# A change to a kernel

A Trainium2 kernel in raw Bass. Each change is traced through the code before it is run; then its result is given, and at the end why.

## The inputs

From the reference program:

~~~python
kernel_name = 'mk_gnn_resnorm_d4_gnn_r8_7e25ef'
~~~

The reference program's inputs, by name, type and shape:

~~~text
x: float32 [6250, 64]
src: int32 [206250]
dst: int32 [206250]
edge_attr_32: float32 [206250, 32]
edge_weight: float32 [206250]
edge_weight_n2: float32 [206250]
L0_gnn_W_low: float32 [64, 64]
L0_gnn_W_high: float32 [64, 64]
L0_gnn_W_mlp: float32 [64, 64]
L0_gnn_av_low: float32 [64, 1]
L0_gnn_av_high: float32 [64, 1]
L0_gnn_av_mlp: float32 [64, 1]
L0_gnn_att_vec: float32 [3, 3]
L1_gnn_u: float32 [16, 1]
L1_gnn_W1: float32 [97, 128]
L1_gnn_b1: float32 [128]
L1_gnn_W2: float32 [128, 64]
L1_gnn_b2: float32 [64]
L2_gnn_g: float32 [64, 256]
L2_gnn_mu: float32 [4, 2]
L2_gnn_sigma: float32 [4, 2]
L2_gnn_root: float32 [64, 64]
L2_gnn_bias: float32 [64]
L3_gnn_W1: float32 [64, 160]
L3_gnn_b1: float32 [64]
L3_gnn_W2: float32 [64, 64]
L3_gnn_b2: float32 [64]
L3_gnn_w_ih: float32 [192, 64]
L3_gnn_w_hh: float32 [192, 64]
L3_gnn_b_ih: float32 [192]
L3_gnn_b_hh: float32 [192]
~~~

## The kernel

This version passes the check below. Parts that the changes do not touch are left out, as marked.

~~~python
import concourse.bass as bass
from concourse import mybir
from contextlib import ExitStack
P = 128
CB = 32
BE = P * CB
SC = 10
SR = P * SC
NR = 4
SUB = 7
D = 64
F = 32
RW = F + 4
AT_DST, AT_LOW, AT_HIGH, AT_SRC = F, F + 1, F + 2, F + 3
HID = 128
W = 128
# ... lines 17 to 35 left out
    z.n, z.e, z.NBK, z.EP = n, e, blocks, blocks * BE
    z.NT, z.NP, z.NB = tiles, tiles * P, tiles // TB
# ... lines 38 to 46 left out
def at(g, size=1):
    return bass.ds(g * size, size)
# ... lines 49 to 64 left out
    def sb(name, shape, dt=fp32):
        return ctx.enter_context(nc.sbuf_tensor(name, shape, dt))
    def ps(name, shape, dt=fp32):
        return ctx.enter_context(nc.psum_tensor(name, shape, dt))
    def sem(name):
        return nc.alloc_semaphore(name)
    return sb, ps, sem
def setup(nc, z, k, a):
    NBK = z.NBK
    with ExitStack() as ctx:
        sb, ps, sem = make(nc, ctx)
# ... lines 76 to 103 left out
        x_in = sem("x_in")
# ... lines 105 to 118 left out
            def _(act):
                act.dma_start(src_g[:, :], a["src_rows"].rearrange("(g e) -> g e", g=NBK)).then_inc(rows_loaded, 16)
                act.dma_start(dst_i[:, :], a["dst_pc"]).then_inc(dst_loaded, 16)
                act.wait_ge(lo_ready, 1)
                act.dma_start(a["lo_d"], lo_b[:, :]).then_inc(lo_out, 16)
                act.wait_ge(lo_out, 16)
# ... lines 125 to 196 left out
def placing(nc, z, k, a):
    NT, NBK, HC = z.NT, z.NBK, CB // 2
    BK = 8
    with ExitStack() as ctx:
        sb, ps, sem = make(nc, ctx)
        row = [sb(f"row{j}", [P, CB, RW]) for j in range(3)]
# ... lines 203 to 216 left out
        grid = [sb(f"grid{j}", [P, NT, RW]) for j in range(3)]
        dst_f = sb("dst_f", [P, NT])
        drel = [sb(f"drel{j}", [P, NT]) for j in range(3)]
# ... lines 220 to 233 left out
        row_in = [sem(f"row_in{j}") for j in range(3)]
        rows_out = [sem(f"rows_out{j}") for j in range(3)]
        lo_in = sem("lo_in")
        grid_in = [sem(f"grid_in{j}") for j in range(3)]
# ... lines 238 to 241 left out
            sem(n) for n in ("hot_ready", "lo_hot_ready", "cum_ready", "upto_ready", "found_ready", "found_read",
                             "sec_ready", "tot_ready", "place_ready", "val_ready", "hot16_ready", "sub_done", "grid_used",
                             "drel_ready", "deg_ready", "ones16_set", "placing_starts"))
        NS = NT // SUB
        gv = a["pay_d"][0:z.grid_rows, :].rearrange("(b l s) w -> b l (s w)", l=P, s=NT)
# ... lines 247 to 253 left out
        with nc.Block() as block:
            @block.sync
            def _(sp):
                def load_grid(b, i, j):
                    sp.wait_ge(rows_out[j], i * (CB * 16) + CB * 16)
                    sp.sem_inc(starts, 1)
                    sp.wait_ge(grid_used, b + 1)
                    sp.sem_inc(starts, 1)
                    sp.dma_start(grid[j][:, :, :].rearrange("p s w -> p (s w)"),
                                 gv[at(b)].rearrange("b l w -> (b l) w")).then_inc(grid_in[j], 16)
# ... lines 264 to 279 left out
            def _(pool):
                def stage(b, i, j):
                    pool.wait_ge(filled[j], i * 32 + 32)
                    pool.wait_ge(row_in[j], i * 16 + 16)
                    pool.wait_ge(place_ready, b + 1)
                    pool.sem_inc(k.pool_steps, 1)
                    for c in range(CB):
                        pool.indirect_dma_start(a["pay_d"][:, :], bass.IndirectOffsetOnAxis(ap=place[j][:, c:c + 1], axis=0),
                                                row[j][:, c, :], None).then_inc(rows_out[j], 16)
                over_thirds(pool, NBK, stage)
            @block.scalar
            def _(act):
                sc = nc.scalar
                def keep(b, i, j):
                    act.wait_ge(drel_ready, b + 1)
                    act.dma_start(a["drel_d"][at(b)].rearrange("b p s -> (b p) s"), drel[j][:, :]).then_inc(drel_out[j], 16)
                    act.wait_ge(deg_ready, b + 1)
                    act.dma_start(a["deg_w_d"][at(b), :], deg_w[j][:, :]).then_inc(deg_out[j], 16)
                def mark(b, i, j):
                    for u in range(NS):
                        act.wait_ge(val_ready, b * NS + (u + 1))
                        sc.activation(hot16[u % 2][:, :], onehot[u % 2][:, :, :].rearrange("p s w -> p (s w)"),
                                      ACT.Copy).then_inc(hot16_ready, 1)
# ... lines 303 to 318 left out
            def _(pe):
                mm = nc.tensor.matmul
# ... lines 321 to 373 left out
            def _(dve):
# ... lines 375 to 392 left out
                def ranks(b):
                    for h in range(2):
                        part = slice(h * HC, (h + 1) * HC)
# ... lines 396 to 491 left out
def over_rounds(eng, z, k, body):
    thirds = z.NBK // 3
    rounds = n_rounds(eng, k)
# ... lines 495 to 502 left out
def over_triples(eng, z, k, prepare, finish):
    thirds = z.NBK // 3
    rounds = n_rounds(eng, k)
# ... lines 506 to 514 left out
def n_rounds(eng, k):
    return eng.value_load(k.counts_i[0:1, 0:1], min_val=1, max_val=NR)
# ... lines 517 to 522 left out
def layer0_rest(nc, z, k, a):
    NBK = z.NBK
    with ExitStack() as ctx:
        sb, ps, sem = make(nc, ctx)
        row = [sb(f"r0_row{j}", [P, SC, RW]) for j in range(3)]
# ... lines 528 to 546 left out
        row_in = [sem(f"r0_row_in{j}") for j in range(3)]
        x_in = [sem(f"r0_x_in{j}") for j in range(3)]
# ... lines 549 to 551 left out
        with nc.Block() as block:
            @block.sync
            def _(sp):
                sp.dma_start(deg_w[:, :], a["deg_w_d"].rearrange("(a g) w -> a (g w)", a=1)).then_inc(deg_in, 16)
                def body(n, m, b, j, r):
                    sp.wait_ge(free, n + 1)
                    sp.sem_inc(k.sync_steps, 1)
                    sp.dma_start(row[j][:, :, :].rearrange("p c w -> p (c w)"),
                                 sv[bass.ds(b * NR + r, 1)].rearrange("k p w -> (k p) w")).then_inc(row_in[j], 16)
                    sp.dma_start(zv[at(b)], a["none"]).then_inc(cleared, 16)
                    sp.dma_start(dv[at(b)], a["far"]).then_inc(cleared, 16)
                over_rounds(sp, z, k, body)
                sp.dma_start(a["drel_d"][NR * NBK].rearrange("p s -> (p s)"), a["far"][0, 0:P * z.NT]).then_inc(cleared, 16)
                rounds = n_rounds(sp, k)
# ... lines 566 to 571 left out
            def _(pool):
                def body(n, m, b, j, r):
                    pool.wait_ge(row_in[j], m * 16 + 16)
                    pool.sem_inc(k.pool_steps, 1)
                    for c in range(SC):
                        pool.indirect_dma_start(xs[j][:, c, :], None, a["x"][:, :],
                                                bass.IndirectOffsetOnAxis(ap=row[j][:, c, AT_SRC:AT_SRC + 1].bitcast(i32), axis=0)
                                                ).then_inc(x_in[j], 16)
                over_rounds(pool, z, k, body)
            @block.scalar
            def _(act):
                count = n_windows(act, k)
                def body(n, m, b, j, r):
                    before = windows_before(act, z, k, m)
                    with act.Fori(0, count) as w:
                        act.wait_ge(onehot_ready[j], before + m + w + 1)
                        nc.scalar.activation(hot16[j][:, :], onehot[j][:, :, :].rearrange("p c w -> p (c w)"),
                                             ACT.Copy).then_inc(hot16_ready[j], 1)
                over_rounds(act, z, k, body)
            @block.tensor
            def _(pe):
                mm = nc.tensor.matmul
# ... lines 594 to 685 left out
def layer0_nodes(nc, z, k, a):
    with ExitStack() as ctx:
        sb, ps, sem = make(nc, ctx)
# ... lines 689 to 705 left out
        consts_in, x_in, staged, mm, relu, feats, sig, logit, expd, eps_in, eps_out, done = (
# ... lines 707 to 811 left out
        sb, ps, sem = make(nc, ctx)
# ... lines 813 to 822 left out
    NT = z.NT
    with ExitStack() as ctx:
        sb, ps, sem = make(nc, ctx)
# ... lines 826 to 836 left out
            def _(pe):
                nc.tensor.matmul(below[:, :], k.after[:, :], k.cnt_sec[:, :], start=True, stop=True).then_inc(sums, 1)
                nc.tensor.matmul(total[:, :], k.ones[:, :], k.cnt_sec[:, :], start=True, stop=True).then_inc(sums, 1)
            @block.gpsimd
            def _(pool):
                pool.iota(steps_i[:, :], pattern=[[4096, z.pairs]], base=3 * 2048, channel_multiplier=0).then_inc(iotas, 1)
                pool.iota(trash_i[:, :], pattern=[[P, 3 * SC]], base=z.SR4, channel_multiplier=1).then_inc(iotas, 1)
# ... lines 844 to 874 left out
def layer1_scatter(nc, z, k, a):
    NT = z.NT
    with ExitStack() as ctx:
        sb, ps, sem = make(nc, ctx)
        row = [sb(f"s_row{j}", [P, SC, RW]) for j in range(3)]
        place = [sb(f"s_place{j}", [P, SC], i32) for j in range(3)]
        nothing = sb("s_nothing", [P, 4 * RW])
# ... lines 882 to 889 left out
        ident_b = sb("s_ident_b", [P, P], bf16)
# ... lines 891 to 897 left out
        turned = ps("s_turned", [P, 2, 1024], bf16)
        cum = ps("s_cum", [P, 512])
        found = ps("s_found", [P, 512])
        row_in = [sem(f"s_row_in{j}") for j in range(3)]
# ... lines 902 to 908 left out
        with nc.Block() as block:
# ... lines 910 to 921 left out
                def body(n, m, b, j, r):
                    sp.wait_ge(rows_out[j], m * (SC * 16) + 16)
                    sp.sem_inc(k.sync_steps, 1)
                    sp.dma_start(row[j][:, :, :].rearrange("p c w -> p (c w)"),
                                 sv[bass.ds(b * NR + r, 1)].rearrange("k p w -> (k p) w")).then_inc(row_in[j], 16)
                over_rounds(sp, z, k, body)
            @block.gpsimd
            def _(pool):
# ... lines 930 to 936 left out
                def body(n, m, b, j, r):
                    pool.wait_ge(place_ready, n + 1)
                    pool.sem_inc(k.pool_steps, 1)
                    for c in range(SC):
                        pool.indirect_dma_start(a["sorted_d"][:, :], bass.IndirectOffsetOnAxis(ap=place[j][:, c:c + 1], axis=0),
                                                row[j][:, c, :], None).then_inc(rows_out[j], 16)
                over_rounds(pool, z, k, body)
                rounds = pool.value_load(k.counts_i[0:1, 0:1], min_val=1, max_val=NR)
# ... lines 945 to 948 left out
            def _(act):
                sc = nc.scalar
                def body(n, m, b, j, r):
                    act.wait_ge(keys_ready, n + 1)
                    sc.activation(keys[:, :, :], key[:, :].unsqueeze(2).to_broadcast([P, SC, P]), ACT.Copy).then_inc(bc_in, 1)
                    act.wait_ge(turned_ready, n + 1)
                    sc.activation(lo_hot[:, 0:8 * P], turned[:, 0, :], ACT.Copy).then_inc(lo_hot_ready, 1)
                    sc.activation(lo_hot[:, 8 * P:SC * P], turned[:, 1, 0:2 * P], ACT.Copy).then_inc(lo_hot_ready, 1)
                over_rounds(act, z, k, body)
            @block.tensor
            def _(pe):
                mm = nc.tensor.matmul
# ... lines 961 to 1033 left out
def layer1_scan(nc, z, k, a):
    TU = 4
    S = TU * P
    with ExitStack() as ctx:
        sb, ps, sem = make(nc, ctx)
# ... lines 1039 to 1052 left out
        laid, key_laid, turned, keys_ready, same_ready, cut_ready, scanned, back_ready, st_ready, starts = (
            sem(n) for n in ("laid_out", "key_laid_out", "turned", "keys_ready", "same_ready", "cut_ready", "scanned", "back_ready", "st_ready", "store_starts"))
        with nc.Block() as block:
            @block.sync
            def _(sp):
                pairs = scan_pairs(sp, z, k)
                def step(j, b):
                    wait(sp, laid, j - 1)
                    wait(sp, key_laid, j - 1)
                    sp.sem_inc(starts, 1)
                    for q in range(4):
                        sp.dma_start(ld[b][:, q, :], quarter(a["sorted_d"], z, pairs, q, j)).then_inc(ld_in[b], 16)
                over_pairs(sp, pairs, step)
# ... lines 1066 to 1146 left out
            def _(dve):
                v = nc.vector
                def step(j, b):
# ... lines 1150 to 1153 left out
                    first = isinstance(j, int) and j == 0
# ... lines 1155 to 1161 left out
def layer1_nodes(nc, z, k, a):
    Z = 3 * F + 2
    with ExitStack() as ctx:
        sb, ps, sem = make(nc, ctx)
# ... lines 1166 to 1190 left out
        with nc.Block() as block:
            @block.sync
            def _(sp):
                sp.dma_start(w1[0:Z - 1, :], a["L1_gnn_W1"]).then_inc(consts_in, 16)
                sp.dma_start(w1[Z - 1:Z, :], a["L1_gnn_b1"].rearrange("(a h) -> a h", a=1)).then_inc(consts_in, 16)
                sp.dma_start(w2[:, :], a["L1_gnn_W2"]).then_inc(consts_in, 16)
                sp.dma_start(b2[:, :], a["L1_gnn_b2"].rearrange("(a h) -> a h", a=1).to_broadcast([P, D])).then_inc(consts_in, 16)
                sp.dma_start(u[:, :], a["L1_gnn_u"][0:1, :].to_broadcast([P, 1])).then_inc(consts_in, 16)
                pairs = scan_pairs(sp, z, k)
                for q in range(3):
                    sp.dma_start(edge[:, q, :], quarter(a["scan_d"], z, pairs, q + 1, -1)[P - 1:P, 3 * 2 * F:4 * 2 * F]
                                 .to_broadcast([P, 2 * F])).then_inc(edge_in, 16)
            @block.gpsimd
            def _(pool):
                for t in range(z.NT):
                    pool.indirect_dma_start(ends[:, t, :], None, a["scan_d"][:, :],
                                            bass.IndirectOffsetOnAxis(ap=k.end_i[:, t:t + 1], axis=0)).then_inc(ends_in, 16)
            @block.vector
            def _(dve):
# ... lines 1210 to 1228 left out
                def features(b):
# ... lines 1230 to 1233 left out
                    for q in range(4):
                        part = ends[:, at(b, TB), :] if q == 3 else edge[:, q, :].unsqueeze(1).to_broadcast([P, TB, 2 * F])
# ... lines 1236 to 1294 left out
        sb, ps, sem = make(nc, ctx)
# ... lines 1296 to 1304 left out
def layer2_tables(nc, z, k, a):
    with ExitStack() as ctx:
        sb, ps, sem = make(nc, ctx)
# ... lines 1308 to 1319 left out
        with nc.Block() as block:
            @block.sync
            def _(sp):
                sp.dma_start(mu[:, :, :], a["L2_gnn_mu"].unsqueeze(0).to_broadcast([P, 4, 2])).then_inc(consts_in, 16)
                sp.dma_start(sigma[:, :, :], a["L2_gnn_sigma"].unsqueeze(0).to_broadcast([P, 4, 2])).then_inc(consts_in, 16)
                sp.wait_ge(xg_ready, 2)
                sp.dma_start(a["xg_d"].rearrange("(t p) w -> p t w", p=P), xg[:, :, :]).then_inc(xg_out, 16)
                sp.wait_ge(xg_out, 16)
            @block.gpsimd
            def _(pool):
                pool.tensor_copy(xg[:, :, 0:D], k.x[:, :].rearrange("p (t d) -> p t d", d=D)).then_inc(xg_ready, 1)
            @block.scalar
            def _(act):
# ... lines 1333 to 1336 left out
                def keep(b, s):
                    source = left[b % 2] if s else scaled[b % 2][:, :, :, :].rearrange("p t k d -> p (t k d)")
                    nc.scalar.activation(k.y[s][:, b * TB:(b + 1) * TB, :].rearrange("p t w -> p (t w)"), source[:, :],
                                         ACT.Copy).then_inc(part_ready, 1)
# ... lines 1341 to 1348 left out
            def _(dve):
# ... lines 1350 to 1382 left out
                def rest(b, s, source):
                    part = k.y[s][:, b * TB:(b + 1) * TB, :].rearrange("p t w -> p (t w)")
                    dve.wait_ge(part_ready, 3 * b + s + 1)
                    v.tensor_tensor(left[b % 2][:, :], source, part, ALU.subtract).then_inc(left_ready, 1)
# ... lines 1387 to 1394 left out
def layer2_edges(nc, z, k, a):
    NBK, NT = z.NBK, z.NT
    NS = NT // SUB
    with ExitStack() as ctx:
        sb, ps, sem = make(nc, ctx)
        row = [sb(f"g_row{j}", [P, SC, RW]) for j in range(3)]
        xs = [sb(f"g_x{j}", [P, SC, D + 4]) for j in range(3)]
        drel = [sb(f"g_drel{j}", [P, NT]) for j in range(3)]
        val = sb("g_val", [P, SC, 4, D])
        hot = [sb(f"g_hot{u}", [P, SUB, W], bf16) for u in range(NS)]
# ... lines 1405 to 1409 left out
        win_s = ps("g_win_s", [P, 2, 512])
        row_in = [sem(f"g_row_in{j}") for j in range(3)]
        drel_in = [sem(f"g_drel_in{j}") for j in range(3)]
# ... lines 1413 to 1418 stand in the diff
            def _(sp):
                def load_drel(n, j):
                    sp.dma_start(drel[j][:, :], a["drel_d"][at(n)].rearrange("n p s -> (n p) s")).then_inc(drel_in[j], 16)
                def body(n, m, b, j, r):
                    sp.wait_ge(free, n + 1)
                    sp.sem_inc(k.sync_steps, 1)
                    load_drel(n, j)
                    sp.dma_start(row[j][:, :, :].rearrange("p c w -> p (c w)"),
                                 sv[bass.ds(b * NR + r, 1)].rearrange("k p w -> (k p) w")).then_inc(row_in[j], 16)
                over_rounds(sp, z, k, body)
                rounds = n_rounds(sp, k)
                sp.wait_ge(free, rounds * NBK + 1)
                sp.sem_inc(k.sync_steps, 1)
                load_drel(rounds * NBK, 0)
            @block.gpsimd
            def _(pool):
                def body(n, m, b, j, r):
                    pool.wait_ge(row_in[j], m * 16 + 16)
                    pool.sem_inc(k.pool_steps, 1)
                    for c in range(SC):
# ... lines 1439 to 1441 left out
                        pool.indirect_dma_start(xs[j][:, c, :], None, a["xg_d"][:, :],
                                                bass.IndirectOffsetOnAxis(ap=row[j][:, c, AT_SRC:AT_SRC + 1].bitcast(i32), axis=0)
                                                ).then_inc(x_in[j], 16)
                over_rounds(pool, z, k, body)
            @block.tensor
            def _(pe):
                mm = nc.tensor.matmul
                count = n_windows(pe, k)
                def body(n, m, b, j, r):
                    before = windows_before(pe, z, k, n)
                    pe.wait_ge(fast_read, n + 1)
                    for u in range(NS):
                        pe.wait_ge(hot_ready, n * NS + (u + 1))
                        for s in range(SUB):
                            t = u * SUB + s
                            for h in range(2):
                                for q in range(3):
# ... lines 1459 to 1464 stand in the diff
                        for c in range(SC):
                            for h in range(2):
                                last = mm(win_s[:, h, 0:WS], val[:, c, 2 * h:2 * h + 2, :].rearrange("p k d -> p (k d)"),
# ... lines 1468 to 1473 stand in the diff
                dve.sem_inc(free, 3)
                dve.sem_inc(fast_read, 1)
                dve.sem_inc(hot_used, NS)
                def hots(n, m, j):
                    dve.wait_ge(drel_in[j], m * 16 + 16)
                    for u in range(NS):
                        dve.wait_ge(hot_used, n * NS + (u + 1))
                        v.tensor_tensor(hot[u][:, :, :], k.iota[:, :].unsqueeze(1).to_broadcast([P, SUB, W]),
                                        drel[j][:, u * SUB:(u + 1) * SUB].unsqueeze(2).to_broadcast([P, SUB, W]),
                                        ALU.is_equal).then_inc(hot_ready, 1)
# ... lines 1484 to 1487 left out
                def second(n, m, b, j):
                    dve.wait_ge(row_in[j], m * 16 + 16)
# ... lines 1490 to 1493 left out
                    dve.wait_ge(x_in[j], m * (SC * 16) + SC * 16)
# ... lines 1495 to 1521 left out
def layer2_nodes(nc, z, k, a):
    with ExitStack() as ctx:
        sb, ps, sem = make(nc, ctx)
# ... lines 1525 to 1535 left out
        consts_in, staged, turned, xt_ready, mm, products_read, eps_in, eps_out, done = (
# ... lines 1537 to 1539 left out
        with nc.Block() as block:
            @block.sync
            def _(sp):
                gv = a["L2_gnn_g"].rearrange("i (h two d) -> two i h d", h=2, two=2)
                for two in range(2):
                    sp.dma_start(g_w[two * D:(two + 1) * D, :, :], gv[two]).then_inc(consts_in, 16)
                sp.dma_start(root_w[:, :], a["L2_gnn_root"]).then_inc(consts_in, 16)
                sp.dma_start(bias[:, :], a["L2_gnn_bias"].rearrange("(a h) -> a h", a=1).to_broadcast([P, D])).then_inc(consts_in, 16)
# ... lines 1548 to 1586 left out
            def _(dve):
                v = nc.vector
                dve.wait_ge(consts_in, 16 * 4)
                with dve.Fori(0, z.NB) as b:
                    dve.drain()
                    dve.wait_ge(mm, b + 1)
                    part = lambda kk: pb[:, kk, 0:TB * D].rearrange("p (t d) -> p t d", d=D)
# ... lines 1594 to 1612 left out
        sb, ps, sem = make(nc, ctx)
# ... lines 1614 to 1617 left out
def layer3_tables(nc, z, k, a):
    with ExitStack() as ctx:
        sb, ps, sem = make(nc, ctx)
# ... lines 1621 to 1629 left out
        consts_in, staged, turned, xt_ready, products, pq_ready, one_set, zero_out, pq_out = (
# ... lines 1631 to 1637 left out
        with nc.Block() as block:
# ... lines 1639 to 1659 left out
            def _(dve):
# ... lines 1661 to 1665 left out
                for b in range(z.NB):
                    part, q = parts[b % 2], k.pq[:, b * TB:(b + 1) * TB, D:2 * D]
# ... lines 1668 to 1677 left out
                    v.tensor_copy(part[:, :, 2, :], left[:, :, :]).then_inc(parts_ready, 1)
            @block.scalar
            def _(act):
                sc = nc.scalar
                for b in range(z.NB):
                    wait(act, turned, b)
                    sc.activation(xs[:, :], k.x[:, b * TB * D:(b + 1) * TB * D], ACT.Copy).then_inc(staged, 1)
                    act.wait_ge(turned, b + 1)
                    wait(act, products, b)
                    for h, (t0, t1_) in enumerate(halves):
                        sc.activation(xt[0:D, t0 * P:t1_ * P], xt_ps[:, h, 0:(t1_ - t0) * P], ACT.Copy).then_inc(xt_ready, 1)
                    act.wait_ge(products, b + 1)
                    for h, (t0, t1_) in enumerate(halves):
                        sc.activation(k.pq[:, b * TB + t0:b * TB + t1_, :],
                                      pq_ps[:, h, 0:(t1_ - t0) * P].rearrange("p (t d) -> p t d", d=P), ACT.Copy).then_inc(pq_ready, 1)
            @block.tensor
            def _(pe):
                pe.wait_ge(consts_in, 16 * 3)
                pe.wait_ge(one_set, 3)
                for b in range(z.NB):
# ... lines 1698 to 1702 left out
                    last.then_inc(turned, 1)
# ... lines 1704 to 1709 left out
def layer3_edges(nc, z, k, a):
    NBK, NT = z.NBK, z.NT
    NS = NT // SUB
    SA = 4
    SB = SUB - SA
    LAG = 3
# ... lines 1716 to 1731 stand in the diff
        parts = [sb(f"m_parts{u}", [P, SUB, 4 * D], bf16) for u in range(RING)]
# ... lines 1733 to 1751 stand in the diff
                             "m_pre_ready", "m_added", "m_hi_ready", "m_left_ready", "m_mid_ready", "m_lo_ready", "m_hid_used", "m_fast_ready", "m_turned_s", "m_copied_s",
                             "m_pre_s_ready", "m_added_s", "m_hid_s_ready", "m_onehot_ready", "m_win_ready", "m_kept", "m_row_kept"))
        sv = sec_view(z, a)
        gv = a["pay_d"][0:z.grid_rows, :].rearrange("(b l s) w -> b l (s w)", l=P, s=NT)
        with nc.Block() as block:
            @block.sync
            def _(sp):
                sp.wait_ge(consts_set, 1)
                for c in range(SA):
# ... lines 1761 to 1784 stand in the diff
                    pool.wait_ge(row_in[j], m * 16 + 16)
                    pool.sem_inc(k.pool_steps, 1)
                    for c in range(SC):
# ... lines 1788 to 1790 left out
                        pool.indirect_dma_start(ps_x[j][:, c, :], None, a["from_src_d"][:, :],
                                                bass.IndirectOffsetOnAxis(ap=row[j][:, c, AT_SRC:AT_SRC + 1].bitcast(i32), axis=0)
                                                ).then_inc(x_in[j], 16)
                        pool.indirect_dma_start(qs_x[j][:, c, :], None, a["from_dst_d"][:, :],
                                                bass.IndirectOffsetOnAxis(ap=row[j][:, c, AT_DST:AT_DST + 1].bitcast(i32), axis=0)
                                                ).then_inc(x_in[j], 16)
                over_rounds(pool, z, k, body)
            @block.tensor
            def _(pe):
                mm, turn = nc.tensor.matmul, nc.tensor.transpose
                count = n_windows(pe, k)
# ... lines 1802 to 1820 stand in the diff
                        mm(out[:, first * D:(first + size) * D], ea_t[u % 2][0:size * F, o:o + P], w_four[0:size * F, 0:size * D],
# ... lines 1822 to 1832 stand in the diff
                    for s in range(SUB):
                        end = u == NS - 1 and s == SUB - 1
                        def high():
                            return mm(win[:, :], parts[u % RING][:, s, 0:2 * D], hot[u][:, s, :], start=(u == 0 and s == 0), stop=end)
                        def low():
                            return mm(win[:, :], parts[u % RING][:, s, 2 * D:4 * D], hot[u][:, s, :], start=False, stop=False)
# ... lines 1839 to 1845 left out
                def turn_second(n, m, j):
                    pe.wait_ge(row_kept, n + 1)
                    pe.wait_ge(added_s, n + 1)
                    for t in range(3):
                        c = slice(t * SA, min((t + 1) * SA, SC))
                        size = (c.stop - c.start) * F
                        last = turn(pre_s[0:size, 0, t * P:(t + 1) * P], ea_row[:, t * SA * F:t * SA * F + size], k.ident[:, :])
                    last.then_inc(turned_s, 1)
                def before_relu_second(n):
                    pe.wait_ge(copied_s, n * 2 + 2)
                    pe.wait_ge(added_s, n + 1)
                    for t in range(3):
                        size = min((t + 1) * SA, SC) - t * SA
                        o = (t % 2) * SA * D
                        last = mm(pre_s[:, t // 2, o:o + size * D], ea_s[0:size * F, t * P:(t + 1) * P], w_four[0:size * F, 0:size * D],
                                  start=True, stop=True)
# ... lines 1862 to 1868 stand in the diff
                        if u + 1 < NS:
                            turn_in(n, j, u + 1)
                        before_relu(n, j, u)
# ... lines 1872 to 1877 left out
                    with pe.Fori(0, count) as w:
                        pe.wait_ge(hid_s_ready, n + 1)
                        pe.wait_ge(onehot_ready, before + n + w + 1)
                        for c in range(SC):
                            last = mm(win_s[:, :], hid_s[:, c * D:(c + 1) * D], onehot[:, c, :], start=(c == 0), stop=(c == SC - 1))
# ... lines 1883 to 1885 left out
                over_rounds(pe, z, k, body)
            @block.scalar
            def _(act):
                sc = nc.scalar
# ... lines 1890 to 1896 stand in the diff
                def high(n, u):
                    act.wait_ge(added, n * NS + (u + 3))
                    act.wait_ge(hid_used, n * NS + (u + (NS - 1 if u < LAG else NS + 2 - RING)))
                    sc.activation(parts[u % RING][:, :, 0:D], hid[u % 3][:, :].rearrange("p (s d) -> p s d", d=D), ACT.Relu).then_inc(hi_ready, 1)
# ... lines 1901 to 1910 stand in the diff
                    for u in range(NS):
                        if u + 1 < NS:
                            copies(n, u + 1)
                        if u == 1:
                            act.wait_ge(row_in[j], m * 16 + 16)
# ... lines 1916 to 1922 stand in the diff
                            sc.activation(ea_s[0:2 * F, 2 * P:3 * P], pre_s[0:2 * F, 0, 2 * P:3 * P], ACT.Copy).then_inc(copied_s, 1)
                        if u == 5:
                            act.wait_ge(added_s, n + 2)
                            sc.activation(hid_s[:, :], hid_s[:, :], ACT.Relu).then_inc(hid_s_ready, 1)
# ... lines 1927 to 1929 left out
                    middle(n, NS - 1)
                over_rounds(act, z, k, body)
            @block.vector
# ... lines 1933 to 1939 stand in the diff
                dve.sem_inc(fast_ready, 1)
                dve.sem_inc(added_s, 1)
                dve.sem_inc(added, 2)
                def bf_hot(n, j, u):
                    v.tensor_tensor(hot[u][:, :, :], k.iota[:, :].unsqueeze(1).to_broadcast([P, SUB, W]),
                                    drel[j][:, u * SUB:(u + 1) * SUB].unsqueeze(2).to_broadcast([P, SUB, W]),
                                    ALU.is_equal).then_inc(hot_ready, 1)
                def add_src(n, u):
                    dve.wait_ge(pre_ready, n * NS + (u + NS + 2))
                    v.tensor_tensor(hid[u % 3][:, :].rearrange("p (s d) -> p s d", d=D),
                                    pre[u % 2][:, 0:SUB * D].rearrange("p (s d) -> p s d", d=D),
                                    k.pq[:, u * SUB:(u + 1) * SUB, 0:D], ALU.add).then_inc(added, 1)
                def take_high(n, u):
                    dve.wait_ge(hi_ready, n * NS + (u + 1))
                    v.scalar_tensor_tensor(left[u % RING][:, :].rearrange("p (s d) -> p s d", d=D),
                                           hid[u % 3][:, :].rearrange("p (s d) -> p s d", d=D), 0.0,
                                           parts[u % RING][:, :, 0:D], ALU.max, ALU.subtract).then_inc(left_ready, 1)
                def take_middle(n, u):
                    dve.wait_ge(mid_ready, n * NS + (u + 1))
                    v.tensor_tensor(parts[u % RING][:, :, 2 * D:3 * D], left[u % RING][:, :].rearrange("p (s d) -> p s d", d=D),
                                    parts[u % RING][:, :, D:2 * D], ALU.subtract).then_inc(lo_ready, 1)
                def expand():
                    v.tensor_tensor(onehot[:, :, :], k.steps[:, :].unsqueeze(1).to_broadcast([P, SC, WS]),
                                    rel[:, :].unsqueeze(2).to_broadcast([P, SC, WS]), ALU.is_equal)
                    dve.drain().then_inc(onehot_ready, 1)
                def second(n, m, b, j):
                    dve.wait_ge(row_in[j], m * 16 + 16)
                    v.tensor_copy(dst_f[:, :], row[j][:, :, AT_DST].bitcast(i32))
                    v.tensor_scalar(cols[:, :], k.shift[:, :], k.base[0:1, at(b)], float(z.NP), ALU.add, ALU.min)
                    dve.drain()
                    v.tensor_scalar(rel[:, :], dst_f[:, :], k.base[:, at(b)], None, ALU.subtract)
                    dve.drain()
# ... lines 1972 to 1980 stand in the diff
                def body(n, m, b, j, r):
                    before = windows_before(dve, z, k, n)
                    base = dve.value_load(k.base_i[0:1, at(b)], min_val=0, max_val=z.n)
                    nxt, nj = n + 1, (j + 1) % 3
                    for u in range(NS):
# ... lines 1986 to 1990 left out
                        if u == LAG:
                            dve.wait_ge(drel_in[nj], (m + (j == 2)) * 16 + 16)
# ... lines 1993 to 1995 left out
                        else:
                            bf_hot(nxt, nj, u - LAG)
                        if u == 1:
# ... lines 1999 to 2009 stand in the diff
                    take_middle(n, NS - 1)
                    with dve.Fori(0, count) as w:
                        col = dve.value_load(cols[0:1, bass.ds(w, 1)], min_val=0, max_val=z.NP)
# ... lines 2013 to 2018 left out
                    v.tensor_tensor(k.acc0[:, bass.ds(base, W)], win[:, :], k.acc0[:, bass.ds(base, W)], ALU.add).then_inc(fast_ready, 1)
# ... lines 2020 to 2022 left out
def layer3_nodes(nc, z, k, a):
    GT = 4 * D
    with ExitStack() as ctx:
        sb, ps, sem = make(nc, ctx)
# ... lines 2027 to 2043 left out
        (consts_in, ones_set, staged, turned, copied, summed, gates_ready, rz_ready, n_ready, n_done, eps_in, eps_out, done) = (
            sem(n) for n in ("n_consts", "n_ones", "n_staged", "n_turned", "n_copied", "n_summed", "gates_ready", "rz_ready",
                             "n_ready", "n_done", "n_var_ready", "n_std_ready", "x4_ready"))
        halves = ((0, 4), (4, TB))
        with nc.Block() as block:
            @block.sync
            def _(sp):
                sp.dma_start(w2[0:D, :], a["L3_gnn_W2"]).then_inc(consts_in, 16)
                sp.dma_start(w2[D:2 * D, :], a["L3_gnn_W2"]).then_inc(consts_in, 16)
                sp.dma_start(deg[:, :], a["deg_d"].rearrange("(a n) -> a n", a=1)).then_inc(consts_in, 16)
                sp.dma_start(w_ih[0:D, :], a["L3_gnn_w_ih"]).then_inc(consts_in, 16)
                sp.dma_start(w_hh[0:D, :], a["L3_gnn_w_hh"]).then_inc(consts_in, 16)
                sp.dma_start(b2[:, :], a["L3_gnn_b2"].rearrange("(a h) -> a h", a=1)).then_inc(consts_in, 16)
                sp.dma_start(w_ih[D:D + 1, :], a["L3_gnn_b_ih"].rearrange("(a h) -> a h", a=1)).then_inc(consts_in, 16)
                sp.dma_start(w_hh[D:D + 1, :], a["L3_gnn_b_hh"].rearrange("(a h) -> a h", a=1)).then_inc(consts_in, 16)
# ... lines 2059 to 2065 left out
            def _(act):
                sc = nc.scalar
                def stage(b):
                    sc.activation(xs[:, :], k.x[:, at(b, TB * D)], ACT.Copy).then_inc(staged, 1)
                    sc.activation(hs[:, :], k.acc0[:, at(b, TB * P)], ACT.Copy).then_inc(staged, 1)
                    sc.activation(dg[:, :], deg[:, at(b, TB * P)], ACT.Copy).then_inc(staged, 1)
                def copies(b):
                    act.wait_ge(turned, b + 1)
# ... lines 2074 to 2147 left out
        sb, ps, sem = make(nc, ctx)
# ... lines 2149 to 2152 left out
            def _(sp):
                sp.dma_start(out[0:full * P, :].rearrange("(t p) d -> p t d", p=P),
                             k.x[:, 0:full * D].rearrange("p (t d) -> p t d", d=D)).then_inc(out_done, 16)
                if rest:
                    sp.dma_start(out[full * P:z.n, :], k.x[0:rest, full * D:(full + 1) * D]).then_inc(out_done, 16)
                sp.wait_ge(out_done, 16 + 16 * (rest > 0))
def build(nc, n, e, a, out, stop=None):
    z = sizes(n, e)
    with ExitStack() as ctx:
        sb, ps, sem = make(nc, ctx)
# ... lines 2163 to 2167 left out
        k.ident = sb("ident", [P, P])
        k.before = sb("before", [P, P])
        k.after = sb("after", [P, P])
        k.iota = sb("iota", [P, P])
        k.steps = sb("steps_ws", [P, WS])
        k.iota_p = sb("iota_p", [P, 1])
# ... lines 2174 to 2179 left out
        k.win_at = sb("win_at", [1, NR * z.NBK], i32)
        k.shift = sb("shift", [1, MW])
        k.cnt_dst = sb("cnt_dst", [P, z.NT])
        k.cnt_src = sb("cnt_src", [P, z.NT])
        k.cnt_sec = sb("cnt_sec", [P, z.NT])
# ... lines 2185 to 2195 stand in the diff
        a["deg_d"] = dram("deg_d", (z.NP,))
        a["xg_d"] = dram("xg_d", (z.NP, D + 4))
        a["from_src_d"] = dram("from_src_d", (z.NP, D))
        a["from_dst_d"] = dram("from_dst_d", (z.NC, D))
        a["parts_d"] = dram("parts_d", (z.NC, 3 * D), bf16)
# ... lines 2201 to 2272 left out
~~~

## The check

Each version is built for the chip and then run in the instruction-level simulator with its race detector on. The run must end, and the outputs must be finite and agree with the reference within bounds. A version can fail by a data race, a semaphore race, a deadlock, NaN or inf, wrong values, a read of memory that it has not written, or a refusal by the build. The simulator fills memory that was never written with NaN and refuses most reads of bytes that still belong to an earlier tile.

## Change 1, to the kernel above

~~~diff
--- before.py
+++ after.py
@@ -1413,6 +1413,10 @@
         x_in = [sem(f"g_x_in{j}") for j in range(3)]
         free, hot_ready, hot_used, fast_ready, fast_read, onehot_ready, win_ready = (
             sem(n) for n in ("g_free", "g_hot_ready", "g_hot_used", "g_fast_ready", "g_fast_read", "g_onehot_ready", "g_win_ready"))
+        turned, copied = sem("g_drel_turned"), sem("g_drel_copied")
+        stored = [sem(f"g_drow_stored{j}") for j in range(3)]
+        drow = [sb(f"g_drow{j}", [z.NT, P], bf16) for j in range(3)]
+        drel_t = ps("g_drel_t", [P, 512])[0:z.NT, 0:P]
         sv = sec_view(z, a)
         with nc.Block() as block:
             @block.sync
@@ -1459,6 +1463,10 @@
                                     last = mm(win[:, h, 0:W], k.y[q][:, t, h * P:(h + 1) * P], hot[u][:, s, :],
                                               start=(t == 0 and q == 0), stop=(t == NT - 1 and q == 2))
                         last.then_inc(hot_used, 1)
+                        if u == 3:
+                            pe.wait_ge(drel_in[j], m * 16 + 16)
+                            pe.wait_ge(copied, n + 1)
+                            nc.tensor.transpose(drel_t[:, :], drel[j][:, :], k.ident[:, :]).then_inc(turned, 1)
                     pe.sem_inc(fast_ready, 1)
                     with pe.Fori(0, count) as w:
                         pe.wait_ge(onehot_ready, before + n + w + 1)
@@ -1468,6 +1476,22 @@
                                           onehot[:, c, :], start=(c == 0), stop=(c == SC - 1))
                         last.then_inc(win_ready, 1)
                 over_rounds(pe, z, k, body)
+            @block.scalar
+            def _(act):
+                act.sem_inc(copied, 1)
+                for j in range(3):
+                    act.sem_inc(stored[j], 16)
+                def body(n, m, b, j, r):
+                    act.wait_ge(turned, n + 1)
+                    act.wait_ge(stored[j], m * 16 + 16)
+                    nc.scalar.activation(drow[j][:, :], drel_t[:, :], ACT.Copy).then_inc(copied, 1)
+                    act.wait_ge(copied, n + 2)
+                    act.dma_start(a["drow_d"][at(n)].rearrange("n s p -> (n s) p"), drow[j][:, :]).then_inc(stored[j], 16)
+                over_rounds(act, z, k, body)
+                rounds = n_rounds(act, k)
+                for j in range(3):
+                    act.wait_ge(stored[j], rounds * (NBK // 3 * 16) + 16)
+                    act.sem_inc(k.act_steps, 1)
             @block.vector
             def _(dve):
                 v = nc.vector
@@ -1716,16 +1740,15 @@
     RING = LAG + 1
     with ExitStack() as ctx:
         sb, ps, sem = make(nc, ctx)
-        grid = [sb(f"m_grid{j}", [P, NT, RW]) for j in range(3)]
+        grid = sb("m_grid", [P, NT, RW])
         drel = [sb(f"m_drel{j}", [P, NT]) for j in range(3)]
         row = [sb(f"m_row{j}", [P, SC, RW]) for j in range(3)]
         q_win = [sb(f"m_q_win{j}", [W, 3 * D], bf16) for j in range(3)]
         ps_x = [sb(f"m_from_src{j}", [P, SC, D]) for j in range(3)]
         qs_x = [sb(f"m_from_dst{j}", [P, SC, D]) for j in range(3)]
         w_four = sb("m_w_four", [P, SA * D])
-        ident_b = sb("m_ident_b", [P, P], bf16)
         hot = [sb(f"m_hot{u}", [P, SUB, W], bf16) for u in range(NS)]
-        hot_t = [sb(f"m_hot_t{u}", [W, SUB * P], bf16) for u in range(2)]
+        hot_t = [sb(f"m_hot_t{j}", [W, NT * P], bf16) for j in range(3)]
         ea_t = [sb(f"m_ea_t{u}", [P, 2 * P]) for u in range(2)]
         hid = [sb(f"m_hid{u}", [P, SUB * D]) for u in range(3)]
         left = [sb(f"m_left{u}", [P, SUB * D]) for u in range(RING)]
@@ -1733,19 +1756,20 @@
         ea = [sb(f"m_ea{j}", [P, NT * F]) for j in range(3)]
         ea_row = sb("m_ea_row", [P, SC * F])
         ea_s = sb("m_ea_s", [P, 3 * P])
-        both = sb("m_both", [P, SC * D])
         hid_s = sb("m_hid_s", [P, SC * D])
         onehot = sb("m_onehot", [P, SC, WS])
         dst_f = sb("m_dst_f", [P, SC])
         rel = sb("m_rel", [P, SC])
         cols = sb("m_cols", [1, MW], i32)
-        turn_ps = ps("m_turn_ps", [W, 1024], bf16)
         ea_ps = ps("m_ea_ps", [P, 512])
         pre = [ps(f"m_pre{u}", [P, 512]) for u in range(2)]
         pre_s = ps("m_pre_s", [P, 2, 512])
         win = ps("m_win", [P, 512])[:, 0:W]
         win_s = ps("m_win_s", [P, 512])[0:D, 0:WS]
-        grid_in, drel_in, row_in, x_in, q_in = ([sem(f"m_{what}_in{j}") for j in range(3)] for what in ("grid", "drel", "row", "x", "q"))
+        drel_in, row_in, x_in, q_in = ([sem(f"m_{what}_in{j}") for j in range(3)] for what in ("drel", "row", "x", "q"))
+        grid_in = sem("m_grid_in")
+        drow_in = [sem(f"m_drow_in{j}") for j in range(3)]
+        marked = sem("m_marked")
         (consts_in, consts_set, free, hot_ready, turned, copied, pre_ready, added, hi_ready, left_ready, mid_ready, lo_ready, hid_used, fast_ready,
          turned_s, copied_s, pre_s_ready, added_s, hid_s_ready, onehot_ready, win_ready, kept, row_kept) = (
             sem(n) for n in ("m_consts_in", "m_consts_set", "m_free", "m_hot_ready", "m_turned", "m_copied",
@@ -1761,24 +1785,30 @@
                     sp.dma_start(w_four[c * F:(c + 1) * F, c * D:(c + 1) * D], a["L3_gnn_W1"][2 * D:2 * D + F, :]).then_inc(consts_in, 16)
                 def load_drel(n, j):
                     sp.dma_start(drel[j][:, :], a["drel_d"][at(n)].rearrange("n p s -> (n p) s")).then_inc(drel_in[j], 16)
-                def load_grid(b, j):
-                    sp.dma_start(grid[j][:, :, :].rearrange("p s w -> p (s w)"),
-                                 gv[at(b)].rearrange("b l w -> (b l) w")).then_inc(grid_in[j], 16)
+                def load_drow(n, j):
+                    sp.dma_start(hot_t[j][:, :], a["drow_d"][at(n)].rearrange("n s p -> n (s p)").to_broadcast([W, NT * P])).then_inc(drow_in[j], 16)
+                def load_grid(n, b):
+                    sp.wait_ge(kept, n + 1)
+                    sp.sem_inc(k.sync_steps, 1)
+                    sp.dma_start(grid[:, :, :].rearrange("p s w -> p (s w)"),
+                                 gv[at(b)].rearrange("b l w -> (b l) w")).then_inc(grid_in, 16)
                 def body(n, m, b, j, r):
                     base = sp.value_load(k.base_i[0:1, at(b)], min_val=0, max_val=z.n)
                     sp.wait_ge(free, n + 1)
                     sp.sem_inc(k.sync_steps, 1)
                     load_drel(n, j)
+                    load_drow(n, j)
                     sp.dma_start(row[j][:, :, :].rearrange("p c w -> p (c w)"),
                                  sv[bass.ds(b * NR + r, 1)].rearrange("k p w -> (k p) w")).then_inc(row_in[j], 16)
-                    load_grid(b, j)
                     sp.dma_start(q_win[j][:, :], a["parts_d"][bass.ds(base, W), :]).then_inc(q_in[j], 16)
+                    load_grid(n, b)
                 over_rounds(sp, z, k, body)
                 rounds = n_rounds(sp, k)
                 sp.wait_ge(free, rounds * NBK + 1)
                 sp.sem_inc(k.sync_steps, 1)
                 load_drel(rounds * NBK, 0)
-                load_grid(0, 0)
+                load_drow(0, 0)
+                load_grid(rounds * NBK, 0)
             @block.gpsimd
             def _(pool):
                 def body(n, m, b, j, r):
@@ -1802,19 +1832,18 @@
                 pe.sem_inc(pre_ready, NS + 1)
                 pe.sem_inc(hid_used, NS + 1)
                 pe.sem_inc(pre_s_ready, 1)
-                pe.wait_ge(consts_set, 2 + RING)
+                pe.wait_ge(consts_set, 1 + RING)
                 pe.wait_ge(consts_in, 16 * SA)
                 def turn_in(n, j, u):
-                    pe.wait_ge(hot_ready, n * NS + (u + 1))
-                    pe.wait_ge(copied, n * (3 * NS) + (3 * u + 1))
-                    for s in range(SUB):
-                        turn(turn_ps[:, s * P:(s + 1) * P], hot[u][:, s, :], ident_b[:, :])
+                    pe.wait_ge(copied, n * (2 * NS) + (2 * u + 1 if u else 3))
                     o = (u % 2) * 2 * P
                     first, second = u * SUB * F, (u * SUB + SA) * F
                     turn(ea_ps[:, o:o + P], ea[j][:, first:first + SA * F], k.ident[:, :])
                     turn(ea_ps[0:SB * F, o + P:o + 2 * P], ea[j][:, second:second + SB * F], k.ident[:, :]).then_inc(turned, 1)
                 def before_relu(n, j, u):
-                    pe.wait_ge(copied, n * (3 * NS) + (3 * u + 4))
+                    pe.wait_ge(copied, n * (2 * NS) + (2 * u + 5))
+                    if u == 0:
+                        pe.wait_ge(marked, n + 1)
                     pe.wait_ge(added, n * NS + (u + 1))
                     out = pre[u % 2]
                     for first, size, o in ((0, SA, 0), (SA, SB, P)):
@@ -1822,11 +1851,12 @@
                            start=True, stop=False)
                         for s in range(first, first + size):
                             for q in range(3):
-                                last = mm(out[:, s * D:(s + 1) * D], hot_t[u % 2][:, s * P:(s + 1) * P],
+                                last = mm(out[:, s * D:(s + 1) * D], hot_t[j][:, (u * SUB + s) * P:(u * SUB + s + 1) * P],
                                           q_win[j][:, q * D:(q + 1) * D], start=False,
                                           stop=(q == 2 and s == first + size - 1))
                     last.then_inc(pre_ready, 1)
                 def reduce(n, u):
+                    pe.wait_ge(hot_ready, n * NS + (u + 1))
                     pe.wait_ge(lo_ready, n * NS + (u + 1))
                     if u == 0:
                         pe.wait_ge(fast_ready, n + 1)
@@ -1862,7 +1892,7 @@
                     last.then_inc(pre_s_ready, 1)
                 def body(n, m, b, j, r):
                     before = windows_before(pe, z, k, n)
-                    pe.wait_ge(kept, n + 1)
+                    pe.wait_ge(kept, n + 2)
                     pe.wait_ge(q_in[j], m * 16 + 16)
                     turn_in(n, j, 0)
                     for u in range(NS):
@@ -1890,7 +1920,6 @@
                 def copies(n, u):
                     act.wait_ge(turned, n * NS + (u + 1))
                     act.wait_ge(pre_ready, n * NS + (u + NS))
-                    sc.activation(hot_t[u % 2][:, :], turn_ps[:, 0:SUB * P], ACT.Copy).then_inc(copied, 1)
                     o = (u % 2) * 2 * P
                     sc.activation(ea_t[u % 2][:, 0:P], ea_ps[:, o:o + P], ACT.Copy).then_inc(copied, 1)
                     sc.activation(ea_t[u % 2][0:SB * F, P:2 * P], ea_ps[0:SB * F, o + P:o + 2 * P], ACT.Copy).then_inc(copied, 1)
@@ -1901,10 +1930,11 @@
                 def middle(n, u):
                     act.wait_ge(left_ready, n * NS + (u + 1))
                     sc.activation(parts[u % RING][:, :, D:2 * D], left[u % RING][:, :].rearrange("p (s d) -> p s d", d=D), ACT.Copy).then_inc(mid_ready, 1)
-                def keep(m, j):
-                    act.wait_ge(grid_in[j], m * 16 + 16)
-                    sc.activation(ea[j][:, :].rearrange("p (s f) -> p s f", f=F), grid[j][:, :, 0:F], ACT.Copy).then_inc(kept, 1)
-                act.sem_inc(copied, 1)
+                def keep(n, j):
+                    act.wait_ge(grid_in, n * 16 + 16)
+                    sc.activation(ea[j][:, :].rearrange("p (s f) -> p s f", f=F), grid[:, :, 0:F], ACT.Copy).then_inc(kept, 1)
+                act.sem_inc(copied, 3)
+                act.sem_inc(kept, 1)
                 keep(0, 0)
                 def body(n, m, b, j, r):
                     copies(n, 0)
@@ -1916,7 +1946,7 @@
                             act.wait_ge(pre_s_ready, n + 1)
                             sc.activation(ea_row[:, :].rearrange("p (c f) -> p c f", f=F), row[j][:, :, 0:F], ACT.Copy).then_inc(row_kept, 1)
                         if u == 6:
-                            keep(m + (j == 2), (j + 1) % 3)
+                            keep(n + 1, (j + 1) % 3)
                         if u == 3:
                             act.wait_ge(turned_s, n + 1)
                             sc.activation(ea_s[:, 0:2 * P], pre_s[:, 0, 0:2 * P], ACT.Copy).then_inc(copied_s, 1)
@@ -1933,7 +1963,6 @@
             def _(dve):
                 v = nc.vector
                 v.memset(w_four[:, :], 0.0).then_inc(consts_set, 1)
-                v.tensor_copy(ident_b[:, :], k.ident[:, :]).then_inc(consts_set, 1)
                 for part in parts:
                     v.memset(part[:, :, 3 * D:4 * D], 0.0).then_inc(consts_set, 1)
                 dve.sem_inc(free, 3)
@@ -1972,9 +2001,12 @@
                     expand()
                 def second_sum(n, m, j):
                     dve.wait_ge(x_in[j], m * (2 * SC * 16) + 2 * SC * 16)
-                    v.tensor_tensor(both[:, :], ps_x[j][:, :, :].rearrange("p c d -> p (c d)"),
-                                    qs_x[j][:, :, :].rearrange("p c d -> p (c d)"), ALU.add)
+                    v.tensor_tensor(ps_x[j][:, :, :], ps_x[j][:, :, :], qs_x[j][:, :, :], ALU.add)
                 count = n_windows(dve, k)
+                def mark(n, m, j):
+                    dve.wait_ge(drow_in[j], m * 16 + 16)
+                    v.tensor_scalar(hot_t[j][:, :], hot_t[j][:, :], k.iota_p[:, 0:1], None, ALU.is_equal).then_inc(marked, 1)
+                mark(0, 0, 0)
                 dve.wait_ge(drel_in[0], 16)
                 for u in range(NS - LAG):
                     bf_hot(0, 0, u)
@@ -1999,11 +2031,14 @@
                             second(n, m, b, j)
                         if u == 3:
                             second_sum(n, m, j)
+                        if u == 5:
+                            mark(nxt, m + (j == 2), nj)
                         if u == 4:
                             dve.drain()
                             dve.wait_ge(pre_s_ready, n + 2)
                             for h, part in ((0, slice(0, 8 * D)), (1, slice(8 * D, SC * D))):
-                                v.tensor_tensor(hid_s[:, part], pre_s[:, h, 0:part.stop - part.start], both[:, part], ALU.add)
+                                v.tensor_tensor(hid_s[:, part], pre_s[:, h, 0:part.stop - part.start],
+                                                ps_x[j][:, :, :].rearrange("p c d -> p (c d)")[:, part], ALU.add)
                             dve.drain().then_inc(added_s, 1)
                     take_high(n, NS - 1)
                     take_middle(n, NS - 2)
@@ -2185,11 +2220,13 @@
         k.cnt_grid = sb("cnt_grid", [P, z.NT])
         k.sync_steps = sem("sync_steps")
         k.pool_steps = sem("pool_steps")
+        k.act_steps = sem("act_steps")
         dram = lambda name, shape, dt=fp32: nc.dram_tensor(name, shape, dt).ap()
         a["span_d"] = dram("span_d", (z.NBK, 2))
         a["lo_d"] = dram("lo_d", (z.NBK, BE), bf16)
         a["pay_d"] = dram("pay_d", (z.grid_rows + z.sec_rows, RW))
         a["drel_d"] = dram("drel_d", (NR * z.NBK + 1, P, z.NT))
+        a["drow_d"] = dram("drow_d", (NR * z.NBK, z.NT, P), bf16)
         a["deg_w_d"] = dram("deg_w_d", (z.NBK, W))
         a["sorted_d"] = dram("sorted_d", (z.SR4 + 3 * SR, RW))
         a["scan_d"] = dram("scan_d", (z.scan_rows, 2 * F))
~~~

### Trace

1. Hunks in order.
- 1413: layer2_edges gains sems `turned`, `copied`, `stored[3]`, SBUF `drow[j]` [NT, P] bf16 and PSUM `drel_t`.
- 1463: at u == 3 PE transposes `drel[j]` into `drel_t`.
- 1476: a new scalar block copies `drel_t` to `drow[j]` and stores it to `drow_d[n]`.
- 1740/1756: layer3 `grid` goes from 3 buffers to 1. `hot_t` becomes 3 × [W, NT·P] bf16. `ident_b`, `both` and `turn_ps` go. `grid_in` is single; `drow_in` and `marked` are new.
- 1785: `load_drow` is added; `load_grid` waits on `kept`.
- - 1832 to 1892: PE waits on `consts_set`, `copied`, `hot_ready` and `kept` are renumbered or moved, and one on `marked` is added.
- 1920/1930: the ACT copy into `hot_t` goes; `keep` uses n; presets are `copied` 3 and `kept` 1.
- 1963: the `ident_b` copy goes.
- 2001/2031: in-place add on `ps_x[j]`; `mark` is added.
- 2220: `act_steps` and `drow_d`.

2. Layer2 `drel_t`. `copied` starts at 1. Round 0: PE waits `copied >= 1`, turned becomes 1, ACT copies and copied becomes 2. Round n: PE waits n+1, which is the copy of round n−1. The bank alternates cleanly between PE and ACT. The transpose is fp32 [P, NT] to [NT, P], legal while NT ≤ 128; `u == 6` in layer3 implies NS ≥ 7, so NT ≥ 49.

3. Layer2 `drow[j]`. `stored[j]` starts at 16; use m waits 16m+16, the store of use m−1. The DMA follows `wait_ge(copied, n + 2)`, its own copy. The final value is 16 + 16·rounds·NBK/3, equal to the closing wait. `drow_d` rows 0 to rounds·NBK−1 are written before the block ends, and layer3 reads those and row 0.

4. PE is a new reader of `drel[j]`. SP reloads it at round n+3 after `free >= n+4`. Does that increment follow the transpose of round n? The transpose precedes `pe.sem_inc(fast_ready, 1)` and the `win_ready` matmuls on PE. The DVE lines that raise `free` (1495 to 1521) are left out. The extra load `load_drel(rounds * NBK, 0)` has the same dependence. The question stays open on the printed lines.

5. `consts_set`: the w_four memset plus RING memsets give 1 + RING = 5, matching the new wait.

6. `copied` in layer3, against ACT reading `ea_ps`. It starts at 3 and each `copies` adds 2, so after `copies(n, u)` it is 3 + 2(n·NS + u + 1) = 2n·NS + 2u + 5. `before_relu` waits for exactly that.
`turn_in(n, 0)` waits 2n·NS + 3, which is all copies through (n−1, NS−1).
`turn_in(n, u)` for u ≥ 1 waits 2n·NS + 2u + 1. After `copies(n, u−2)` the value is 2n·NS + 2(u−2) + 5 = 2n·NS + 2u + 1. So this wait covers u−2 only, the previous user of the same column half `o = (u % 2) * 2 * P`, and not u−1.
The old wait, 3n·NS + 3u + 1 with preset 1 and 3 per step, equals the value after `copies(n, u−1)`: 1 + 3(n·NS + u). The change drops one step of ordering.

7. Does another wait restore it? PE order in the body is `turn_in(0)`, then at u = 0 `turn_in(1)`, `before_relu(0)`, then at u = 1 `turn_in(2)`, `before_relu(1)`.
Round 0: `turn_in(0,0)` waits copied ≥ 3 and passes; turned becomes 1. `turn_in(0,1)` waits 2·1+1 = 3 and passes at once. It writes `ea_ps[:, 256:384]` and `ea_ps[0:96, 384:512]`.
ACT `copies(0,0)` waits `turned >= 1` and `pre_ready >= NS` (preset NS+1), then reads `ea_ps[:, 0:128]` and `ea_ps[0:96, 128:256]`. Nothing lies between those reads and the two transposes of `turn_in(0,1)`.
Next: `turn_in(0,2)` waits 5, and follows `before_relu(0,0)`, which waits 5 too; both mean `copies(0,0)`. It writes columns 0:256 while `copies(0,1)`, released by turned ≥ 2 and `pre_ready >= NS+1`, reads 256:512. Lines 1872 to 1877 are left out, but they come after `before_relu` and cannot stand between `turn_in(0,0)` and `turn_in(0,1)`.
`ea_ps = ps("m_ea_ps", [P, 512])` in fp32 is 2 KiB per partition, one bank. The Trainium skill, "PSUM — Partial Sum Buffer", states that two engines on one bank × quadrant collide even at disjoint columns, and that guarding must go by bank. Both accesses start at partition 0 and cover the same quadrants. A TensorE write and a ScalarE read of one bank are left unordered, on every u ≥ 1 of every round.

8. `kept` and the single `grid`. Preset 1; `keep(n)` leaves n+2. `load_grid(n)` waits n+1, the copy `keep(n−1)`, so the overwrite follows the read and only one DMA is in flight on `grid_in`. `keep(n)` waits 16n+16. PE waits n+2, its own `ea[j]`. SP stalls in `load_grid(n)` until ACT reaches u == 6 of round n−2; the row, drow and q loads of round n are issued before that stall, and nothing in round n−2 needs later SP work. The last `keep(rounds·NBK)` is fed by the trailing `load_grid`. No cycle appears.

9. `hot_t[j]` and `mark`. `mark(0,0,0)` leaves marked at 1; `mark(n+1)` at u == 5 of round n leaves n+2; `before_relu(n, 0)` waits n+1. The index `m + (j == 2)` gives the right count on `drow_in[nj]`, and the trailing `load_drow(0, 0)` feeds the last mark. The load for n+1 needs `free >= n+2`, available from round n−2. Reuse after PE's reads rests on `free`, whose increment line is left out; `q_win[j]`, read by the same matmuls, shares that guard. The operand is bf16 in place with an fp32 pointer scalar, which DVE accepts. Values: partition w gets (drel[l, s] == w), the transpose of `hot`; integers 0 to 127 are exact in bf16, and the out-of-range values are not printed.

10. Removed waits. `hot_ready` left `turn_in` with the transposes and reappears in `reduce`, now the sole PE reader of `hot`. The removed ACT copy carried no waits of its own; `copies` keeps both.

11. In-place `ps_x[j]`. The add waits on `x_in[j]`, and `dve.drain()` at u == 4 orders it before the read. DVE now touches `ps_x[j]` as late as u == 4; the refill follows `row_in[j]`, hence `free`, not printed.

12. Space. With NT = 49, `hot_t` grows from 3584 to 37632 bytes, while two grids (14112), `both` (2560) and `ident_b` (256) go: about 17 KB net. The total cannot be formed. PSUM in layer3 loses a bank; layer2 gains one, over allocations partly left out.

13. Weighing. Counts on `stored`, `kept`, `marked` and `consts_set` agree, so a hang is unlikely. The open items in steps 4, 9 and 12 are possibilities only. Step 7 is present on every schedule: from round 0 of layer3, `turn_in(0,1)` writes the `ea_ps` bank with no order against `copies(0,0)`. The forecast is a PSUM bank conflict reported as a data race.

Verdict before the run: it fails with a data race (chance of passing: 14 in 100).

### Result

The version failed with a data race.

~~~text
PsumBankConflict: PSUM bank conflict (core 0): Activation READ(m_ea_ps) and the earlier PE WRITE(m_ea_ps) both use PSUM bank 0, partitions 0-31, and nothing orders them: the earlier instruction is PE instruction #30648 and engine Activation is only synchronized with PE instructions through #30646.
Prior Instruction I-16263 :  PE Matmult out=[dt.float32@m_ea_ps_set+384:[[512, 96], [1, 128]]] in=[dt.float32@ident_set:[[128, 128], [1, 128]], dt.float32@m_ea0_set+352:[[1568, 128], [1, 96]]] start_tensor_calc=True stop_tensor_calc=True is_transpose=True tile_size=(128, 128) tile_position=(0, 0)  update:S[m_turned]++1
Current Instruction I-19902 : ACT Activation wait:S[m_pre_ready]>=R[Activation_tmp_19899] out=[dt.float32@m_ea_t0_set:[[256, 128], [1, 128]]] in=[dt.float32@m_ea_ps_set:[[512, 128], [1, 128]], 0, 1, 0] func=ActivationFunctionType.Copy  update:S[m_copied]++1
~~~

## Trying a fix

Step 7 found it. The write at `m_ea_ps_set+384` from `m_ea0_set+352` is the second transpose of `turn_in(0,1)`, PE #30648; the Activation read into `m_ea_t0_set` is `copies(0,0)`, synchronized only through #30646. The wait must cover `copies(n, u-1)`, count 2n·NS + 2u + 3.

~~~diff
--- before.py
+++ after.py
@@ -1836,5 +1836,5 @@
                 pe.wait_ge(consts_in, 16 * SA)
                 def turn_in(n, j, u):
-                    pe.wait_ge(copied, n * (2 * NS) + (2 * u + 1 if u else 3))
+                    pe.wait_ge(copied, n * (2 * NS) + (2 * u + 3))
                     o = (u % 2) * 2 * P
                     first, second = u * SUB * F, (u * SUB + SA) * F
~~~

The new count is reached only by both reads of `copies(n, u-1)`, so no transpose enters the bank before they end; u = 0 keeps its old count. No cycle arises: those copies need `turn_in(n, u-1)` and `before_relu(n, u-2)`, both earlier on PE. No space is added. The remaining risk is a hidden fault where `free` guards `hot_t[j]` and `drel[j]`, whose increments are left out; it is likely sound, so passing is favoured. Chance of passing: 77 in 100.

The patched version passed the check.

The run confirms the one restored count, tested alone; the patched version was not run on a chip. It cures the fault, giving up only the overlap of `turn_in(n, u)` with `copies(n, u-1)`; a full bank per column half would have kept it. The forecast's "`before_relu(n, u-2)`" is one too late: `pre_ready` starts at NS + 1, so `copies(n, u-1)` needs `before_relu(n, u-3)`. Its view of `free` was a guess at left-out lines.

## Why change 1 failed

The rule is in the Trainium skill, "PSUM — Partial Sum Buffer": two engines on one bank × quadrant collide even at disjoint columns. Before the change, `3 * u + 1` on `copied` kept PE out of the bank while ACT read it; the relaxed wait guarded the columns but not the bank. By that page, an overlap on a chip raises an error status and mostly gives the reader wrong data; this was not run on one.

The trace in hindsight. Steps 6 and 7 decided it, and they hold for the pair that the message names.

Step 7's "on every u ≥ 1 of every round" rests partly on left-out PE lines; the message shows u = 1 only. It also settles NT = 49 (1568 / 32), assumed in step 12.

Steps 4, 9 and 11 rested on unprinted `free` increments, and step 12 formed no total. The patched version leaves the `free` waits and every allocation unchanged, and it builds and passes, so the memory fits and the check found no fault there.

To carry over. When the wait before a PE write to PSUM is relaxed to the previous user of the same columns, check whether the alternating halves share one 2 KiB bank. If they do, and the accesses meet in one 32-partition quadrant, the wait must cover the latest access to that bank and quadrant by another engine, or each half needs its own bank.
